# A change to a kernel

A Trainium2 kernel in raw Bass. Each change is traced through the code before it is run; then its result is given, and at the end why.

## The inputs

From the reference program:

~~~python
kernel_name = 'mk_seq_preln_d1_jaxref_r8_18ed53'
~~~

The reference program's inputs, by name, type and shape:

~~~text
L0_attn_x: float32 [4, 512, 128]
L0_attn_W_kqv: float32 [128, 384]
L0_attn_m: float32 [16, 1, 1]
L0_ffn_Wqkv: float32 [6, 128, 3072]
L0_ffn_q_scale: float32 [6, 64]
L0_ffn_k_scale: float32 [6, 64]
L0_ffn_Wo: float32 [6, 1024, 128]
L0_ffn_ln_g: float32 [6, 128]
L0_ffn_ln_b: float32 [6, 128]
L0_ffn_W1: float32 [6, 128, 682]
L0_ffn_b1: float32 [6, 682]
L0_ffn_W2: float32 [6, 341, 128]
L0_ffn_b2: float32 [6, 128]
~~~

## The kernel

This version passes the check below. Parts that the changes do not touch are left out, as marked.

~~~python
from contextlib import ExitStack
import numpy as np
import concourse.bass as bass
from concourse import mybir
F32 = mybir.dt.float32
F32R = mybir.dt.float32r
BF16 = mybir.dt.bfloat16
ALU = mybir.AluOpType
ACT = mybir.ActivationFunctionType
AX_X = mybir.AxisListType.X
P = 128
SEQS, TOK, D = 4, 512, 128
CHUNKS = TOK // P
HEADS = 16
GLOBAL_DIM = D // HEADS
GROUP = 4
SLOT = P // GROUP
MAX_ROW = 3 * GLOBAL_DIM + 4
GROUPS = SEQS * GROUP
STEPS = 2 * CHUNKS
WARM_BURST = 10
WARM_STEP = 1
DEPTH = 6
DIM_HEAD = 64
# ... lines 25 to 31 stand in the diff
NF = len(FFN_TILES)
BODIES = DEPTH * SEQS
HALVES = 2 * BODIES
LN_EPS = 1e-5
MASKED = -1e30
# ... lines 37 to 39 left out
MAX_ROWS = 64
def rotary_constants():
# ... lines 42 to 48 left out
    scale = base[None, :] ** power[:, None]
    scale = np.concatenate([scale, scale], -1).astype(np.float32)
# ... lines 51 to 57 left out
    return np.stack([np.concatenate([x.T, x.T], 0) for x in tables], 1).astype(np.float32)
def shape_constants():
    i = np.arange(P)[:, None]
    causal = np.where(np.arange(P)[None, :] <= i, 0.0, MASKED)
    part = np.arange(P)
    key = np.arange(2 * WINDOW)[None, None, :]
# ... lines 64 to 83 stand in the diff
    blocks = np.concatenate(strips, 1).astype(np.float32)
    eye = np.eye(P, dtype=np.float32)
# ... lines 86 to 93 stand in the diff
    low_q = ((row >= n) & (row < 2 * n)).astype(np.float32)
    low_k = ((row >= 2 * n) & (row < 3 * n)).astype(np.float32)
    real = (row < 3 * n).astype(np.float32)
# ... lines 97 to 107 left out
LOW_Q, LOW_K, SIGN_Q, SIGN_K, M_HI_Q, M_LO_Q, M_HI_K, M_LO_K, C_EPS, C_TINY, C_SHIFT, C_ZERO = range(12)
def build_program(nc, x, w_kqv, m, w_qkv, q_scale, k_scale, w_o, ln_g, ln_b, w_1, b_1, w_2, b_2,
                  rotary, masks, blocks, wide, out):
    with ExitStack() as ctx:
        def sb(name, shape, dt=F32):
            return ctx.enter_context(nc.sbuf_tensor(name, shape, dt))
        def sem(name):
            return ctx.enter_context(nc.semaphore(name))
# ... lines 116 to 132 stand in the diff
            return wide_sb[0:rows, SQUARES + 2 * TOK + i:SQUARES + 2 * TOK + i + 1]
        zero = const(C_ZERO)
        tab_sb = sb("tab_sb", [P, 2 * 4 * TOK])
        scales = sb("scales", [P, 2, DEPTH])
        vecs = sb("vecs", [P, 3, DEPTH])
        b1_sb = sb("b1_sb", [P, 2 * NF, DEPTH])
# ... lines 139 to 178 stand in the diff
        wk_pad = o_feat[:, 1, :]
        add_q = o_feat[:, 2:2 + GROUP, :]
# ... lines 181 to 185 left out
        m_cols = sq_flat[:, 16:16 + 4 * GROUP]
# ... lines 187 to 198 stand in the diff
        o_group = inv_flat[:, 3 * TOK:4 * TOK]
        pt_glob = rot[:].rearrange("p a g i t -> p (a g i t)")[:, 0:3 * GROUP * TOK].rearrange(
            "p (i r q) -> p i r q", i=3, r=GROUP)
# ... lines 202 to 208 stand in the diff
        blocks_sb = blocks_flat.rearrange("p (a b c) -> p a b c", a=3, b=GROUP)
# ... lines 210 to 212 left out
        s_zero = sem("zeroed")
# ... lines 214 to 220 stand in the diff
        p_w1 = sem("pool_w1")
# ... lines 222 to 256 left out
        s_xr = sem("x_shift_loaded")
        s_xc = sem("x_shift_high")
        s_xs = sem("xs_ready")
# ... lines 260 to 266 left out
        s_ln = sem("norm_ln")
        s_r = sem("rnorm")
        s_rd = sem("rnorm_stored")
        s_rb = sem("rnorm_spread")
# ... lines 271 to 277 stand in the diff
        s_nm = sem("max_rows_ready")
        s_st = sem("turned_scores")
        s_e = sem("probs_ready")
        s_sm = sem("sums_ready")
        s_lns = sem("sums_ln")
        s_inv = sem("sums_inverted")
        s_id = sem("inverses_stored")
        s_ib = sem("inverses_spread")
        s_o = sem("attended")
        s_oe = sem("attended_out")
        s_nrm = sem("o_feat_ready")
        f_wo = sem("f_wo")
# ... lines 290 to 304 left out
        f_x = sem("f_x")
# ... lines 306 to 308 left out
        O_BANK, TURN_BANK = bank[6], bank[7]
# ... lines 310 to 318 left out
        PLACE = {step: at for at, step in enumerate(RING)}
# ... lines 320 to 331 left out
        TURNS = turn_order()
        NORMS = [x for x in TURNS if x[0] in "xy"]
        def ring_pair(phase, g, i):
            return ring[PLACE[phase, g, i] % 3]
        F_BANK, N_BANK = bank[6], bank[7]
# ... lines 337 to 344 stand in the diff
            sp.dma_start(x_tok[:], x.rearrange("b (c p) d -> p (b c) d", p=P)).then_inc(s_x, 16)
            sp.dma_start(wide_sb[:], wide).then_inc(s_const, 16)
            sp.dma_start(mask_raw, masks).then_inc(s_const, 16)
# ... lines 348 to 350 left out
            with nc.allow_non_contiguous_dma("sixteen numbers"):
                for r in range(3 * GLOBAL_DIM, 3 * GLOBAL_DIM + 4):
                    sp.dma_start(m_col[r:r + SLOT * (GROUP - 1) + 1:SLOT, :],
# ... lines 354 to 365 stand in the diff
            def load_wo(l):
                sp.dma_start(wo_sb[:], w_o[l, :, :].rearrange("(a p) n -> p a n", p=P)).then_inc(s_wo, 16)
            def load_w1(l, par):
                sp.dma_start(tab_sb[:, par * 4 * TOK:par * 4 * TOK + 2 * FFN], w_1[l, :, :]).then_inc(s_w1, 16)
            def load_w2(l):
                sp.dma_start(w2_sb[:, 0:NF - 1, :], w_2[l, 0:(NF - 1) * P, :].rearrange("(a p) n -> p a n", p=P)
# ... lines 372 to 384 stand in the diff
                    sp.wait_ge(s_rot, m)
                for a in range(2):
                    sp.dma_start(t_sin[a:P - 1 + a:2, :, :], sin_raw[1 - a:P - a:2, :, :]).then_inc(s_swap, 16)
            def store_norms(c, k):
# ... lines 389 to 391 left out
                sp.dma_start(r_rows[k, :, :], r_norm[0:P:SLOT // 2, :]).then_inc(s_rd, 16)
            def spread_norms(c, k):
                if some(c):
                    sp.wait_ge(s_fin, c)
                sp.wait_ge(s_rd, 16 * (c + 1))
# ... lines 397 to 414 stand in the diff
                for a in range(2):
                    n = 2 * g + a
                    nxt = not (last and s == SEQS - 1 and a == 1)
# ... lines 418 to 423 stand in the diff
                            spread_inverses(n - 1, 1 - a)
                        if i == 2 and nxt:
                            spread_norms(2 * n + 2, 0)
# ... lines 427 to 435 stand in the diff
                            sp.wait_ge(f_wo, SEQS * l)
# ... lines 437 to 443 left out
                        if s == 1 and not last and a == 1 and i == 2:
                            sp.wait_ge(s_w1s, l + 1)
                            load_tables(l + 1, 1 - par)
# ... lines 447 to 459 stand in the diff
                load_pair(0, pair)
            with nc.allow_non_contiguous_dma("per-feature parameters, once"):
                for i, src in enumerate((q_scale, k_scale)):
                    cols = src.rearrange("l d -> d l")
                    for h in range(2):
                        base = h * DIM_HEAD
                        for a in range(2):
                            sp.dma_start(scales[base + a:base + DIM_HEAD - 1 + a:2, i, :],
                                         cols[a * DIM_HEAD // 2:(a + 1) * DIM_HEAD // 2, :]).then_inc(s_par, 16)
# ... lines 469 to 478 left out
            sp.dma_start(x_rows, x_flat).then_inc(s_xst, 16)
# ... lines 480 to 489 left out
            for l in range(1, DEPTH - 1):
# ... lines 491 to 497 stand in the diff
                    i = s * CHUNKS + c
                    sp.wait_ge(o_e, i + 1)
                    sp.dma_start(out[s, c * P:(c + 1) * P, :], x_out[:, i, :]).then_inc(s_out, 16)
            sp.wait_ge(s_out, 16 * SEQS * CHUNKS)
# ... lines 502 to 504 left out
        def _(pool):
            pool.memset(m_col[:], 0.0).then_inc(s_zero, 1)
# ... lines 507 to 523 stand in the diff
                dst = rot[:, par, i, :, :]
                pool.tensor_tensor(dst, dst, t_sin[:], ALU.add).then_inc(s_rot, 1)
            def scale_out(n, g, a):
# ... lines 527 to 540 stand in the diff
            def split_w1(l, par):
                pool.wait_ge(s_w1, 16 * (l + 1))
                if some(l):
                    pool.wait_ge(f_h, 2 * NF * SEQS * l)
                raw = tab_sb[:, par * 4 * TOK:par * 4 * TOK + 2 * FFN]
                pool.tensor_tensor(w1_hi[:], raw, zero.to_broadcast([P, 2 * FFN]), ALU.add).then_inc(p_w1, 1)
                pool.wait_ge(p_w1, l + 1)
                pool.tensor_tensor(w1_lo[:], raw, w1_hi[:].bitcast(F32), ALU.subtract).then_inc(s_w1s, 1)
            def scale_tables(l, par):
                pool.wait_ge(s_traw, 16 * (l + 1))
                tables = tab_sb[:, par * 4 * TOK:(par + 1) * 4 * TOK].rearrange("p (i t) -> p i t", i=4)
                for k in range(2):
                    one = pool.tensor_tensor(tables[:, k:4:2, :], tables[:, k:4:2, :],
                                             scales[:, k, bass.ds(l, 1)].unsqueeze(2).to_broadcast([P, 2, TOK]), ALU.mult)
                one.then_inc(s_tab, 1)
            def body(l, s, par, first, last):
                g = SEQS * l + s
                for a in range(2):
                    n = 2 * g + a
                    nxt = not (last and s == SEQS - 1 and a == 1)
                    for i in range(4):
                        if nxt:
# ... lines 563 to 568 stand in the diff
                        if a == 0 and not (last and s == SEQS - 1):
# ... lines 570 to 576 left out
            def split_group(g, k):
                j = 2 * g + k
                pool.wait_ge(a_hi, j + 1)
                pool.tensor_tensor(part_hi[:], part_hi[:], (add_q, add_k)[k][:, g % GROUP, :], ALU.add).then_inc(a_mix, 1)
# ... lines 581 to 603 left out
        def _(pe):
            def three(dst, lhs, rhs, stop=True):
                (lh, ll), (rh, rl) = lhs, rhs
                pe.matmul(dst, lh, rh, start=True, stop=False)
                pe.matmul(dst, lh, rl, start=False, stop=False)
                return pe.matmul(dst, ll, rh, start=False, stop=True)
# ... lines 610 to 753 left out
            def project(g, a, par, i):
# ... lines 755 to 762 left out
                for k in range(2):
                    mm = three(bank[k][:], (w_hi[:, k, pair, :], w_lo[:, k, pair, :]), xs)
                mm.then_inc(s_p, 1)
            def norm2(n, c):
                pe.wait_ge(s_sq, 4 * n + 2 * c + 2)
                if c == 0:
                    pe.wait_ge(s_ve, 4 * n + 2)
                else:
                    pe.wait_ge(s_ve, 4 * n + 4)
                for t in range(4):
                    mm = pe.matmul(N_BANK[SLOT * t:SLOT * (t + 1), :], in_head, sq[:, t // 2, t % 2, :],
                                   start=True, stop=True)
                mm.then_inc(s_n2, 1)
# ... lines 776 to 786 stand in the diff
                    if some(n):
                        pe.wait_ge(s_nm, n)
# ... lines 789 to 801 stand in the diff
                if some(n):
                    pe.wait_ge(s_oe, 2 * n - 1 + u)
                dst = ring[1 + u]
# ... lines 805 to 807 left out
                for pair in range(2):
                    for i in range(CHUNKS):
                        for c in range(4):
                            for h in range(2):
                                rows = slice(DIM_HEAD * h, DIM_HEAD * (h + 1))
                                w = 4 * i + c
                                skip = WINDOW if w == 0 else 0
                                at = pair * 2 * P + i * 2 * WINDOW
                                q0, k0 = 2 * WINDOW * w + 1, 2 * WINDOW * (w - 1) + 1 + 2 * skip
                                mm = pe.matmul(dst[SLOT * c:SLOT * (c + 1), h, at + skip:at + 2 * WINDOW],
# ... lines 818 to 820 left out
                mm.then_inc(s_s, 1)
            def turn_max(n, last):
                pe.wait_ge(s_mx, 2 * n + 2)
# ... lines 824 to 876 stand in the diff
                def out_proj(half):
                    def run():
                        if half == 0:
                            pe.wait_ge(s_nrm, 4 * (f + 1))
                            pe.wait_ge(s_wo, 16 * (l + 1))
                            pe.wait_ge(f_x, f + 1)
                        for a in range(4 * half, 4 * half + 4):
                            mm = pe.matmul(F_BANK[:], wo_sb[:, a, :], o_feat[:, a, :], start=(a == 0),
                                           stop=(a == PAIRS - 1), skip_group_check=True)
                        if half == 1:
                            mm.then_inc(f_wo, 1)
                    return run
                def mean():
# ... lines 890 to 894 left out
                def up(i):
                    def run():
                        at, n = FFN_TILES[i % NF]
                        off = at + (FFN if i < NF else 0)
                        if i == 0:
                            pe.wait_ge(f_ylo, f + 1)
                            pe.wait_ge(s_w1s, l + 1)
                        else:
                            pe.wait_ge(f_he, 2 * NF * f + i)
                        three(F_BANK[0:n, :], (w1_hi[:, off:off + n], w1_lo[:, off:off + n]), (y_hi, y_lo)
                              ).then_inc(f_h, 1)
                    return run
                def down():
                    pe.wait_ge(f_he, 2 * NF * (f + 1))
                    pe.wait_ge(s_w2, 32 * (l + 1))
                    for j, (_, n) in enumerate(FFN_TILES):
                        mm = pe.matmul(F_BANK[:], w2_sb[0:n, j, :], gates[0:n, j, :], start=(j == 0),
                                       stop=(j == NF - 1))
                    mm.then_inc(f_w2, 1)
# ... lines 914 to 917 left out
            def body(g, par, new=True, old=True, last=False):
                mine = ffn_parts(g - 1) if new else {}
                late = ffn_parts(g - 2) if old else {}
                for a in range(2):
# ... lines 922 to 948 left out
                    turned_scores(n, a, 0)
                    if a == 0:
                        late.get("down", nothing)()
# ... lines 952 to 957 stand in the diff
                        mine.get("wo0", nothing)()
                    else:
                        mine.get("g0", nothing)()
# ... lines 961 to 967 stand in the diff
                    else:
                        mine.get("g1", nothing)()
                    attend_local(n, a, 1)
                    if a == 1:
                        mine.get("g2", nothing)()
# ... lines 973 to 1004 left out
        def _(act):
# ... lines 1006 to 1080 left out
            def squares(n, i):
# ... lines 1082 to 1085 left out
                act.activation(sq[:, i % 2, :, :], ring[0][:], ACT.Square).then_inc(s_sq, 1)
            def rnorm(c):
# ... lines 1088 to 1090 left out
                act.activation(r_norm[:], N_BANK[:], ACT.Ln, bias=const(C_TINY), scale=float(2 ** NORM_SHIFT)
                               ).then_inc(s_ln, 1)
                act.wait_ge(s_ln, c + 1)
                act.activation(r_norm[:], r_norm[:], ACT.Exp, bias=const(C_SHIFT), scale=-0.5).then_inc(s_r, 1)
            def value_out(n, a, t):
                act.wait_ge(s_v, 4 * n + t + 1)
                if t == 0 and some(n - 1):
                    act.wait_ge(s_o, n - 1)
                act.activation(v_sb[:, a, t * TOK:(t + 1) * TOK], N_BANK[:], ACT.Copy).then_inc(s_ve, 1)
# ... lines 1100 to 1120 stand in the diff
                    act.wait_ge(f_cen, f + 1)
                    act.activation(sq_f, x_cen, ACT.Square).then_inc(f_sq, 1)
                def rstd_f_():
                    act.wait_ge(f_var, f + 1)
                    act.activation(rstd_f, F_BANK[:], ACT.Ln, bias=const(C_EPS)).then_inc(f_ln, 1)
                    act.wait_ge(f_ln, f + 1)
                    act.activation(rstd_f, rstd_f, ACT.Exp, scale=-0.5).then_inc(f_rstd, 1)
# ... lines 1128 to 1149 left out
            def body(g, new=True, old=True, first=False, last=False):
                mine = ffn_parts(g - 1) if new else {}
                late = ffn_parts(g - 2) if old else {}
                for a in range(2):
# ... lines 1154 to 1179 left out
                    exps(n, 0)
                    if not end:
# ... lines 1182 to 1193 stand in the diff
                squares(0, i)
# ... lines 1195 to 1210 left out
        def _(dve):
# ... lines 1212 to 1323 left out
            def rope(g, a, i):
# ... lines 1325 to 1332 left out
                at = (l % 2) * 4 * TOK
                both = ring[0][:].rearrange("p a t -> p (a t)")
# ... lines 1335 to 1341 stand in the diff
                dve.wait_ge(s_rb, 32 * (2 * n + c + 1))
                dve.wait_ge(s_rot, 4 * n + 2 * c + 2)
                dst = rot[:, a, 2 * c:2 * c + 2, :, :].rearrange("p g i t -> p (g i) t")
# ... lines 1345 to 1427 left out
                        mine.get("mid", nothing)()
# ... lines 1429 to 1435 stand in the diff
            body(0, new=False, old=False)
            body(1, old=False)
            for g in range(2, BODIES - 1):
# ... lines 1439 to 1468 left out
~~~

## The check

Each version is built for the chip and then run in the instruction-level simulator with its race detector on. The run must end, and the outputs must be finite and agree with the reference within bounds. A version can fail by a data race, a semaphore race, a deadlock, NaN or inf, wrong values, a read of memory that it has not written, or a refusal by the build. The simulator fills memory that was never written with NaN and refuses most reads of bytes that still belong to an earlier tile.

## Change 1, to the kernel above

~~~diff
--- before.py
+++ after.py
@@ -25,7 +25,9 @@
 INNER = HEADS * DIM_HEAD
 PAIRS = INNER // P
 WINDOW = 32
-BLOCKS = TOK // WINDOW
+KEYS = 64
+SPAN = KEYS + WINDOW
+STRIPS = TOK // P
 QK_SCALE = 8.0
 FFN = int(D * 4 * 2 / 3)
 FFN_TILES = [(j * P, min(P, FFN - j * P)) for j in range(-(-FFN // P))]
@@ -64,20 +66,15 @@
     query = (part % WINDOW)[:, None, None]
     window = (4 * np.arange(CHUNKS)[None, :, None] + (part // WINDOW)[:, None, None])
     by_query = np.where((key >= query) & (key <= query + WINDOW) & ((window > 0) | (key >= WINDOW)), 0.0, MASKED)
-    token = np.arange(TOK)[None, :]
-    own = np.arange(WINDOW)[:, None]
-    by_key = np.zeros((P, TOK))
-    for e in range(2):
-        ahead = (token - WINDOW * e) % (2 * WINDOW) - own
-        by_key[WINDOW * e:WINDOW * (e + 1)] = np.where((ahead >= 0) & (ahead <= WINDOW) & (token >= WINDOW * e),
-                                                       0.0, MASKED)
-    pick = np.zeros((P, 2, 2, P))
-    for e in range(2):
-        for h in range(2):
-            for k in range(WINDOW):
-                pick[WINDOW * e + k, e, h, k::WINDOW] = 1.0
-            for pair in range(GROUP):
-                pick[MAX_ROWS + 4 * (pair // 2) + 2 * h + pair % 2, e, h, WINDOW * pair:WINDOW * (pair + 1)] = 1.0
+    ahead = np.arange(SPAN)[None, :] - np.arange(KEYS)[:, None]
+    by_key = np.zeros((P, STRIPS, SPAN))
+    by_key[0:KEYS] = np.where((ahead >= 0) & (ahead <= WINDOW), 0.0, MASKED)[:, None, :]
+    by_key = by_key.reshape(P, -1)
+    pick = np.zeros((P, 8, P))
+    for head in range(8):
+        for c in range(2):
+            pick[np.arange(KEYS), head, KEYS * c + np.arange(KEYS)] = 1.0
+            pick[MAX_ROWS + SLOT * c + head, head, KEYS * c:KEYS * (c + 1)] = 1.0
     masks = np.concatenate([by_query.reshape(P, -1), np.eye(P), by_key, pick.reshape(P, -1)], 1).astype(np.float32)
     strips = [np.tile(a.reshape(GROUP, SLOT, P).transpose(1, 0, 2).reshape(SLOT, -1), (GROUP, 1))
               for a in (np.eye(P), causal, causal.T)]
@@ -86,8 +83,8 @@
     mean = np.full((P, P), 1.0 / D, np.float32)
     col = np.arange(SLOT)[None, :]
     in_head = (part[:, None] // DIM_HEAD == col // (SLOT // 2)).astype(np.float32)
-    in_pair = (part[:, None] // SLOT == col // (SLOT // GROUP)).astype(np.float32)
-    squares = np.concatenate([eye, mean, in_head, in_pair], 1)
+    in_part = [np.repeat(part[:, None] // KEYS == c, SLOT, 1).astype(np.float32) for c in range(2)]
+    squares = np.concatenate([eye, mean, in_head] + in_part, 1)
     row = np.arange(P) % SLOT
     n = GLOBAL_DIM
     pos = np.arange(TOK, dtype=np.float32)[None, :]
@@ -116,17 +113,18 @@
         ring = [ctx.enter_context(nc.psum_tensor(f"ring{i}", [P, 2, 512], F32)) for i in range(3)]
         bank = [ring[i // 2][:, i % 2, :] for i in range(6)]
         bank += [ctx.enter_context(nc.psum_tensor(f"bank{i}", [P, 512], F32))[:, :] for i in (6, 7)]
-        MASKS = 2 * P + P + TOK + 4 * P
+        MASKS = 2 * P + P + STRIPS * SPAN + 8 * P
         mask_sb = sb("mask_sb", [P, MASKS], BF16)
         query_mask = mask_sb[:, 0:2 * P]
         eye16 = mask_sb[:, 2 * P:3 * P]
-        warm16 = key_rows = mask_sb[:, 3 * P:3 * P + TOK]
-        pick = [[mask_sb[0:MAX_ROWS + 8, 3 * P + TOK + (2 * e + h) * P:3 * P + TOK + (2 * e + h + 1) * P]
-                 for h in range(2)] for e in range(2)]
-        SQUARES = 2 * P + 2 * SLOT
+        warm16 = mask_sb[:, 3 * P:3 * P + TOK]
+        key_rows = mask_sb[:, 3 * P:3 * P + STRIPS * SPAN]
+        MAX_END = MAX_ROWS + SLOT + 8
+        pick = [mask_sb[0:MAX_END, 3 * P + STRIPS * SPAN + i * P:3 * P + STRIPS * SPAN + (i + 1) * P] for i in range(8)]
+        SQUARES = 2 * P + 3 * SLOT
         wide_sb = sb("wide_sb", [P, SQUARES + 2 * TOK + 12])
         eye, mean_w = (wide_sb[:, i * P:(i + 1) * P] for i in range(2))
-        in_head, in_pair = (wide_sb[:, 2 * P + i * SLOT:2 * P + (i + 1) * SLOT] for i in range(2))
+        in_head, in_low, in_high = (wide_sb[:, 2 * P + i * SLOT:2 * P + (i + 1) * SLOT] for i in range(3))
         q_pos = wide_sb[:, SQUARES:SQUARES + TOK]
         k_pos = wide_sb[:, SQUARES + TOK:SQUARES + 2 * TOK]
         def const(i, rows=P):
@@ -139,40 +137,36 @@
         m_col = sb("m_col", [P, GROUP])
         x_tok = sb("x_tok", [P, SEQS * CHUNKS, D])
         state = sb("state", [P, SEQS * TOK])
-        w_hi = sb("w_hi", [P, 2, PAIRS, P], F32R)
-        w_lo = sb("w_lo", [P, 2, PAIRS, P], F32R)
-        wv_sb = sb("wv_sb", [P, PAIRS, P])
-        w_raw = sb("w_raw", [P, 2, 2, P])
+        w_hi = sb("w_hi", [P, 3, PAIRS, P], F32R)
+        w_lo = sb("w_lo", [P, 3, PAIRS, P], F32R)
+        w_raw = sb("w_raw", [P, 2, 3, P])
         wo_sb = sb("wo_sb", [P, PAIRS, D])
         w1_hi = sb("w1_hi", [P, 2 * FFN], F32R)
         w1_lo = sb("w1_lo", [P, 2 * FFN], F32R)
         w2_sb = sb("w2_sb", [P, NF, D])
         xs_parts = sb("xs_parts", [P, 4, TOK], F32R)
         x_flat = x_tok[:].rearrange("p c d -> p (c d)")
-        x_shift = x_flat[:, 0:2 * TOK].rearrange("p (a t) -> p a t", a=2)
+        x_shift, r_norm, inv_sums, x_mid = (x_flat[:, i * TOK:(i + 1) * TOK] for i in range(4))
         v_sb = sb("v_sb", [P, 2, GROUP * TOK])
         sq = sb("sq", [P, 2, 2, TOK])
         sin_raw = sb("sin_raw", [P, 2, TOK])
-        raw = [sin_raw[:], x_flat[:, 2 * TOK:4 * TOK].rearrange("p (a t) -> p a t", a=2)]
         t_sin = sb("t_sin", [P, 2, TOK])
         rot = sb("rot", [P, 2, GROUP, 2, TOK])
         x_out = rot[:].rearrange("p a g i t -> p (a g i t)")[:, 0:SEQS * TOK].rearrange("p (c d) -> p c d", d=D)
         rot16 = rot[:].bitcast(BF16)
-        probs = sb("probs", [P, 2, 2, TOK])
+        probs = sb("probs", [P, 2, GROUP, STRIPS * SPAN])
         r_all = sb("r_all", [P, 4, TOK])
-        r_norm = sb("r_norm", [P, TOK])
         neg_max = sb("neg_max", [P, 2 * 4 * CHUNKS], BF16)
-        inv_all = sb("inv_all", [P, 2, GROUP, TOK // 2])
-        inv_sums = sb("inv_sums", [P, TOK // 2])
+        inv_all = sb("inv_all", [P, GROUP, TOK])
         o_feat = sb("o_feat", [P, PAIRS, TOK])
         gates = sb("gates", [P, NF, TOK])
-        x_mid = sb("x_mid", [P, TOK])
         y_parts = sb("y_parts", [P, 2, TOK], F32R)
         y_hi, y_lo = y_parts[:, 0, :], y_parts[:, 1, :]
         x_sh = gates[:, 0, :]
         sq_f = y_f = gates[:, 1, :]
         rstd_f, x_cen = q_pos, k_pos
-        mask_raw = gates[:].rearrange("p a t -> p (a t)")[:, 0:MASKS]
+        rot_flat = rot[:].rearrange("p a g i t -> p (a g i t)")
+        mask_raw = rot_flat[:, 12 * TOK:12 * TOK + MASKS]
         blocks_raw = state[:, 0:3 * TOK]
         wkqv_sb = sin_raw[:, 0, 0:3 * P]
         wq_pad = o_feat[:, 0, :]
@@ -187,12 +181,12 @@
         stats = sq_flat[:, TOK:TOK + CHUNKS * 6].rearrange("p (c k) -> p c k", k=6)
         mean_var = sq_flat[:, 2 * TOK:2 * TOK + CHUNKS * 2].rearrange("p (c k) -> p c k", k=2)
         rstd = sq_flat[:, 3 * TOK:3 * TOK + CHUNKS]
-        x_nrm = x_mid[:, :].rearrange("p (c d) -> p c d", c=CHUNKS)
-        probs_flat = probs[:].rearrange("p a b t -> p (a b) t")
+        x_nrm = rot_flat[:, 15 * TOK:16 * TOK].rearrange("p (c d) -> p c d", c=CHUNKS)
+        probs_flat = probs[:].rearrange("p a b t -> p (a b t)")[:, 0:4 * TOK].rearrange("p (a t) -> p a t", a=4)
         xn_t = [probs_flat[:, 0, :], probs_flat[:, 1, :]]
         part_hi = probs_flat[:, 2, :]
         scaled = probs_flat[:, 3, :]
-        inv_flat = inv_all[:].rearrange("p a b t -> p (a b t)")
+        inv_flat = inv_all[:].rearrange("p a t -> p (a t)")
         v_slots = [[o_feat[:, 6, :], o_feat[:, 7, :], gates[:, 0, :], gates[:, 1, :]],
                    [t_sin[:, 0, :], t_sin[:, 1, :], gates[:, 2, :], inv_flat[:, 0:TOK]]]
         row_max = inv_flat[:, TOK:3 * TOK].rearrange("p (b c k) -> p b c k", b=2, c=CHUNKS)
@@ -202,7 +196,7 @@
         ka = [w1_hi[:, 0:TOK], w1_lo[:, 0:TOK], y_hi, y_lo]
         x_rows = nc.dram_tensor("x_rows", (P, SEQS * TOK), F32, kind="Internal").ap()
         r_rows = nc.dram_tensor("r_rows", (2, 8, TOK), F32, kind="Internal").ap()
-        inv_rows = nc.dram_tensor("inv_rows", (2, 2 * 8, TOK // 2), F32, kind="Internal").ap()
+        inv_rows = nc.dram_tensor("inv_rows", (2, 8, TOK), F32, kind="Internal").ap()
         g_inv = sb("g_inv", [P, CHUNKS, GROUP])
         o_glob = v_sb[:, 0, 0:TOK].rearrange("p (c d) -> p c d", c=CHUNKS)
         blocks_flat = v_sb[:, 1, 0:3 * GROUP * P // 2].bitcast(BF16)
@@ -214,7 +208,6 @@
         s_x = sem("x_loaded")
         s_raw = [sem(f"qk_raw{i}_loaded") for i in range(2)]
         s_w = sem("qk_split")
-        s_wv = sem("v_weights_loaded")
         s_xst = sem("x_stored")
         s_xre = sem("x_reloaded")
         p_hi = sem("pool_hi")
@@ -271,7 +264,6 @@
         s_fin = sem("qk_final")
         s_v = sem("v_projected")
         s_ve = sem("v_out")
-        s_cp = sem("qk_out")
         s_s = sem("rounded_scores")
         s_mx = sem("max_ready")
         s_tm = sem("max_turned")
@@ -337,8 +329,8 @@
         HALF = D // 2
         def some(value):
             return not (isinstance(value, int) and value <= 0)
-        def queries(j, e):
-            return min(2 * WINDOW, TOK - WINDOW * j)
+        def queries(b):
+            return min(SPAN, TOK - KEYS * b)
         block = ctx.enter_context(nc.Block())
         @block.sync
         def _(sp):
@@ -354,12 +346,8 @@
                                  m.rearrange("(g h) a b -> h (g a b)", g=GROUP)).then_inc(s_const, 16)
             def load_pair(l, pair):
                 sp.dma_start(w_raw[:, pair % 2, :, :],
-                             w_qkv[l, :, :].rearrange("d (t n) -> d t n", t=3)[:, 0:2, pair * P:(pair + 1) * P]
+                             w_qkv[l, :, :].rearrange("d (t n) -> d t n", t=3)[:, :, pair * P:(pair + 1) * P]
                              ).then_inc(s_raw[pair % 2], 16)
-            def load_values(l, a):
-                at = 2 * INNER + a * INNER // 2
-                sp.dma_start(wv_sb[:, 4 * a:4 * a + 4, :],
-                             w_qkv[l, :, at:at + INNER // 2].rearrange("d (p n) -> d p n", p=4)).then_inc(s_wv, 16)
             def load_tables(l, par):
                 sp.dma_start(tab_sb[:, par * 4 * TOK:(par + 1) * 4 * TOK], rotary.rearrange("p i t -> p (i t)")
                              ).then_inc(s_traw, 16)
@@ -372,13 +360,12 @@
                              ).then_inc(s_w2, 16)
                 sp.dma_start(w2_sb[0:FFN_TILES[-1][1], NF - 1, :], w_2[l, (NF - 1) * P:FFN, :]).then_inc(s_w2, 16)
             def shifted_input(g, s):
-                if some(g - 1):
-                    sp.wait_ge(s_v, PAIRS * (g - 1))
-                    sp.wait_ge(s_xs, g - 1)
+                if some(g):
+                    sp.wait_ge(s_xs, g)
                 sp.wait_ge(f_x, 1 if g < SEQS else g - 2)
                 at = s * TOK
-                sp.dma_start(x_shift[0:HALF, s % 2, :], state[0:HALF, at:at + TOK]).then_inc(s_xr, 16)
-                sp.dma_start(x_shift[HALF:P, s % 2, 1:TOK], state[HALF:P, at:at + TOK - 1]).then_inc(s_xr, 16)
+                sp.dma_start(x_shift[0:HALF, :], state[0:HALF, at:at + TOK]).then_inc(s_xr, 16)
+                sp.dma_start(x_shift[HALF:P, 1:TOK], state[HALF:P, at:at + TOK - 1]).then_inc(s_xr, 16)
             def swap_halves(m):
                 sp.wait_ge(s_sin, m + 1)
                 if some(m):
@@ -397,18 +384,18 @@
                 for h in range(2):
                     sp.dma_start(r_all[DIM_HEAD * h:DIM_HEAD * (h + 1), :, :],
                                  r_rows[k, h:8:2, :].partition_broadcast(DIM_HEAD)).then_inc(s_rb, 16)
-            def store_inverses(n, a):
-                sp.wait_ge(s_inv, n + 1)
-                if some(n - 1):
+            def store_inverses(n, a, u):
+                sp.wait_ge(s_inv, 2 * n + u + 1)
+                if u == 0 and some(n - 1):
                     sp.wait_ge(s_ib, 32 * (n - 1))
-                sp.dma_start(inv_rows[a, :, :], inv_sums[0:P:8, :]).then_inc(s_id, 16)
+                sp.dma_start(inv_rows[a, 4 * u:4 * u + 4, :], inv_sums[0:P:SLOT, :]).then_inc(s_id, 16)
             def spread_inverses(n, a):
                 if some(n):
                     sp.wait_ge(s_nrm, 2 * n)
-                sp.wait_ge(s_id, 16 * (n + 1))
+                sp.wait_ge(s_id, 32 * (n + 1))
                 for h in range(2):
-                    sp.dma_start(inv_all[DIM_HEAD * h:DIM_HEAD * (h + 1), :, :, :].rearrange("p a b t -> p (a b) t"),
-                                 inv_rows[a, 8 * h:8 * h + 8, :].partition_broadcast(DIM_HEAD)).then_inc(s_ib, 16)
+                    sp.dma_start(inv_all[DIM_HEAD * h:DIM_HEAD * (h + 1), :, :],
+                                 inv_rows[a, h:8:2, :].partition_broadcast(DIM_HEAD)).then_inc(s_ib, 16)
             def body(l, s, par, first, last):
                 g = SEQS * l + s
                 l_next = l + 1 if s == SEQS - 1 and not last else None
@@ -418,6 +405,8 @@
                     for i in range(4):
                         if i == 2 and nxt:
                             store_norms(2 * n + 2, 0)
+                        if i == 3:
+                            store_inverses(n, a, 0)
                         if nxt:
                             swap_halves(4 * n + 4 + i)
                         if i == 0 and not (first and s == 0 and a == 0):
@@ -427,9 +416,6 @@
                         if a == 0 and i == 2 and not (last and s == SEQS - 1):
                             shifted_input(g + 1, (s + 1) % SEQS)
                         if l_next is not None:
-                            if i == 0:
-                                sp.wait_ge(s_v, 8 * SEQS * l + 28 + 4 * a)
-                                load_values(l_next, a)
                             sp.wait_ge(s_w, PAIRS * l_next + 4 * a + i - 1)
                             load_pair(l_next, 4 * a + i)
                         if s == 0 and not first and a == 1 and i == 0:
@@ -447,13 +433,11 @@
                     if nxt:
                         store_norms(2 * n + 3, 1)
                         spread_norms(2 * n + 3, 1)
-                    store_inverses(n, a)
+                    store_inverses(n, a, 1)
             def layer(l, par, first=False, last=False):
                 for s in range(SEQS):
                     body(l, s, par, first, last)
             load_tables(0, 0)
-            load_values(0, 0)
-            load_values(0, 1)
             for pair in range(PAIRS):
                 if pair >= 2:
                     sp.wait_ge(s_w, pair - 1)
@@ -491,7 +475,7 @@
                 layer(l, l % 2)
             layer(DEPTH - 1, 1, last=True)
             spread_inverses(HALVES - 1, 1)
-            sp.wait_ge(s_st, 2 * HALVES)
+            sp.wait_ge(s_st, 4 * HALVES)
             sp.dma_start(x_out.rearrange("p c d -> p (c d)"), x_rows).then_inc(s_xre, 16)
             for s in range(SEQS):
                 for c in range(CHUNKS):
@@ -507,17 +491,18 @@
             def split_pair(l, pair):
                 pool.wait_ge(s_raw[pair % 2], 16 * (PAIRS // 2 * l + pair // 2 + 1))
                 hi, lo = w_hi[:, :, pair, :], w_lo[:, :, pair, :]
-                raw = w_raw[:, pair % 2, :, :].rearrange("p t (h a j) -> p t h a j", h=2, a=2)
-                hi, lo = (part.rearrange("p t (h j a) -> p t h a j", h=2, a=2) for part in (hi, lo))
+                raw = w_raw[:, pair % 2, :, :]
+                halves = raw[:, 0:2, :].rearrange("p t (h a j) -> p t h a j", h=2, a=2)
+                hi2, lo2 = (part[:, 0:2, :].rearrange("p t (h j a) -> p t h a j", h=2, a=2) for part in (hi, lo))
                 for a in range(2):
-                    one = pool.tensor_tensor(hi[:, :, :, a, :], raw[:, :, :, a, :],
-                                             zero.unsqueeze(2).unsqueeze(3).to_broadcast([P, 2, 2, DIM_HEAD // 2]), ALU.add)
-                one.then_inc(p_hi, 1)
+                    pool.tensor_tensor(hi2[:, :, :, a, :], halves[:, :, :, a, :],
+                                       zero.unsqueeze(2).unsqueeze(3).to_broadcast([P, 2, 2, DIM_HEAD // 2]), ALU.add)
+                pool.tensor_tensor(hi[:, 2, :], raw[:, 2, :], zero.to_broadcast([P, P]), ALU.add).then_inc(p_hi, 1)
                 pool.wait_ge(p_hi, PAIRS * l + pair + 1)
                 for a in range(2):
-                    one = pool.tensor_tensor(lo[:, :, :, a, :], raw[:, :, :, a, :], hi[:, :, :, a, :].bitcast(F32),
-                                             ALU.subtract)
-                one.then_inc(s_w, 1)
+                    pool.tensor_tensor(lo2[:, :, :, a, :], halves[:, :, :, a, :], hi2[:, :, :, a, :].bitcast(F32),
+                                       ALU.subtract)
+                pool.tensor_tensor(lo[:, 2, :], raw[:, 2, :], hi[:, 2, :].bitcast(F32), ALU.subtract).then_inc(s_w, 1)
             def add(m, par, i):
                 pool.wait_ge(s_cos, m + 1)
                 pool.wait_ge(s_swap, 32 * (m + 1))
@@ -527,14 +512,14 @@
                 pool.wait_ge(s_ib, 32 * (n + 1))
                 pool.wait_ge(s_oe, 2 * n + 2)
                 for u in range(2):
-                    dst = o_feat[:, 4 * a + 2 * u:4 * a + 2 * u + 2, :].rearrange("p g (q t) -> p g q t", q=2)
-                    pool.tensor_tensor(dst, dst, inv_all[:, :, 2 * u:2 * u + 2, :].rearrange("p q g t -> p g q t"),
-                                       ALU.mult).then_inc(s_nrm, 1)
+                    dst = o_feat[:, 4 * a + 2 * u:4 * a + 2 * u + 2, :]
+                    pool.tensor_tensor(dst, dst, inv_all[:, 2 * u:2 * u + 2, :], ALU.mult).then_inc(s_nrm, 1)
             def shifted_parts(g, s):
-                raw, hi, lo = x_shift[:, s % 2, :], xs_parts[:, 2 * (s % 2), :], xs_parts[:, 2 * (s % 2) + 1, :]
+                raw, hi, lo = x_shift, xs_parts[:, 2 * (s % 2), :], xs_parts[:, 2 * (s % 2) + 1, :]
                 pool.wait_ge(s_xr, 32 * (g + 1))
                 if some(g - 1):
                     pool.wait_ge(s_p, PAIRS * (g - 1))
+                    pool.wait_ge(s_v, PAIRS * (g - 1))
                 pool.tensor_tensor(hi, raw, zero.to_broadcast([P, TOK]), ALU.add).then_inc(s_xc, 1)
                 pool.wait_ge(s_xc, g + 1)
                 pool.tensor_tensor(lo, raw, hi.bitcast(F32), ALU.subtract).then_inc(s_xs, 1)
@@ -563,6 +548,7 @@
                             add(4 * n + 4 + i, 1 - a, i)
                         if s == SEQS - 1 and not last:
                             pool.wait_ge(s_p, PAIRS * g + 4 * a + i + 1)
+                            pool.wait_ge(s_v, 4 * (n + 1))
                             split_pair(l + 1, 4 * a + i)
                         if i == 1 and not (first and s == 0 and a == 0):
                             scale_out(n - 1, g, 1 - a)
@@ -776,11 +762,11 @@
             def value_tile(g, a, par, t):
                 n = 2 * g + a
                 if t == 0:
-                    pe.wait_ge(s_wv, 16 * (2 * (g // SEQS) + a + 1))
+                    pe.wait_ge(s_w, PAIRS * (g // SEQS) + 4 * a + 4)
                     if isinstance(n, int) and n == 1:
                         pe.wait_ge(s_ln, 2)
                     elif some(n - 1):
-                        pe.wait_ge(s_lns, n - 1)
+                        pe.wait_ge(s_lns, 2 * n - 2)
                 elif t == 1:
                     pe.wait_ge(s_ve, 4 * n + 1)
                 elif t == 2:
@@ -789,13 +775,13 @@
                     else:
                         pe.wait_ge(s_ln, 1)
                 else:
-                    pe.wait_ge(s_ve, 4 * n + 3)
-                for j in range(4):
-                    for pair in range(GROUP):
-                        at = WINDOW * (4 * t + j)
-                        mm = pe.matmul(N_BANK[SLOT * pair:SLOT * (pair + 1), j * P:(j + 1) * P],
-                                       x_shift[:, par, at:at + WINDOW], wv_sb[:, 4 * a + pair, :], start=True, stop=True)
-                mm.then_inc(s_v, 1)
+                    if some(n):
+                        pe.wait_ge(s_lns, 2 * n - 1)
+                    else:
+                        pe.wait_ge(s_ve, 3)
+                rows = slice(t * P, (t + 1) * P)
+                three(N_BANK[:], (xs_parts[:, 2 * par, rows], xs_parts[:, 2 * par + 1, rows]),
+                      (w_hi[:, 2, 4 * a:4 * a + 4, :], w_lo[:, 2, 4 * a:4 * a + 4, :])).then_inc(s_v, 1)
             def max_scores(n, a, u):
                 if u == 0:
                     pe.wait_ge(s_fin, 2 * n + 2)
@@ -824,53 +810,75 @@
                 if not last:
                     pe.wait_ge(s_ln, 2 * n + 3)
                 else:
-                    pe.wait_ge(s_lns, n)
+                    pe.wait_ge(s_lns, 2 * n)
                 for i in range(CHUNKS):
                     mm = pe.matmul(N_BANK[MAX_ROWS:MAX_ROWS + 8, i * P:(i + 1) * P],
                                    neg_max[:, i:i + 29:CHUNKS], eye16, start=True, stop=True)
                 mm.then_inc(s_tm, 1)
-            def turned_scores(n, a, e):
-                if e == 0:
+            def turned_scores(n, a, u):
+                if u == 0:
                     pe.wait_ge(s_nm, n + 1)
-                dst = ring[1 + e]
-                for h in range(2):
-                    pe.matmul(dst[:, h, :], pick[e][h], key_rows[0:MAX_ROWS + 8, :], start=True, stop=False,
+                else:
+                    pe.wait_ge(s_e, 4 * n + 2)
+                for pair in range(2):
+                    dst = ring[1 + pair]
+                    for h in range(2):
+                        pe.matmul(dst[:, h, 0:STRIPS * SPAN], pick[4 * u + 2 * h + pair], key_rows[0:MAX_END, :],
+                                  start=True, stop=False, skip_group_check=True)
+                    for k in range(STRIPS):
+                        for c in range(2):
+                            at = KEYS * (2 * k + c)
+                            wide_ = queries(2 * k + c)
+                            for h in range(2):
+                                rows = slice(DIM_HEAD * h, DIM_HEAD * (h + 1))
+                                mm = pe.matmul(dst[KEYS * c:KEYS * (c + 1), h, SPAN * k:SPAN * k + wide_],
+                                               rot[rows, a, 2 * u + pair, 1, at:at + KEYS],
+                                               rot[rows, a, 2 * u + pair, 0, at:at + wide_],
+                                               start=False, stop=(k == STRIPS - 1), skip_group_check=True)
+                    mm.then_inc(s_st, 1)
+            def sum_probs(n, u, last):
+                pe.wait_ge(s_e, 4 * n + 2 * u + 2)
+                if u == 0:
+                    if not last:
+                        pe.wait_ge(s_ve, 4 * n + 7)
+                    else:
+                        pe.wait_ge(s_nm, n + 1)
+                else:
+                    if not last:
+                        pe.wait_ge(s_ln, 2 * n + 4)
+                    else:
+                        pe.wait_ge(s_lns, 2 * n + 1)
+                strips = probs[:, u, :, :].rearrange("p i (k s) -> p i k s", s=SPAN)
+                for i in range(GROUP):
+                    dst = N_BANK[SLOT * i:SLOT * (i + 1), :].rearrange("p (k s) -> p k s", s=P)
+                    pe.matmul(dst[:, :, 0:SPAN], in_low, strips[:, i, :, :], start=True, stop=False,
                               skip_group_check=True)
-                for j in range(e, BLOCKS, 2):
-                    at, wide_ = WINDOW * j, queries(j, e)
-                    for pair in range(GROUP):
-                        for h in range(2):
-                            rows = slice(DIM_HEAD * h, DIM_HEAD * (h + 1))
-                            mm = pe.matmul(dst[SLOT * pair:SLOT * (pair + 1), h, at:at + wide_],
-                                           rot[rows, a, pair, 1, at:at + WINDOW], rot[rows, a, pair, 0, at:at + wide_],
-                                           start=False, stop=(j + 2 >= BLOCKS), skip_group_check=True)
-                mm.then_inc(s_st, 1)
-            def sum_probs(n, last):
-                pe.wait_ge(s_e, 2 * n + 2)
-                if not last:
-                    pe.wait_ge(s_ln, 2 * n + 4)
-                else:
-                    pe.wait_ge(s_nm, n + 1)
-                for e in range(2):
-                    for t in range(4):
-                        q = (t % 2) * TOK // 2
-                        mm = pe.matmul(N_BANK[SLOT * t:SLOT * (t + 1), 0:TOK // 2], in_pair,
-                                       probs[:, e, t // 2, q:q + TOK // 2], start=(e == 0), stop=(e == 1))
+                for i in range(GROUP):
+                    dst = N_BANK[SLOT * i:SLOT * (i + 1), :].rearrange("p (k s) -> p k s", s=P)
+                    pe.matmul(dst[:, :, KEYS:P], in_high, strips[:, i, :, 0:KEYS], start=False, stop=False,
+                              skip_group_check=True)
+                for i in range(GROUP):
+                    dst = N_BANK[SLOT * i:SLOT * (i + 1), :].rearrange("p (k s) -> p k s", s=P)
+                    mm = pe.matmul(dst[:, 1:STRIPS, 0:WINDOW], in_high, strips[:, i, 0:STRIPS - 1, KEYS:SPAN],
+                                   start=False, stop=True, skip_group_check=True)
                 mm.then_inc(s_sm, 1)
-            def attend_local(n, a, e):
-                if e == 0:
+            def attend_local(n, a, turn):
+                if turn == 0:
                     pe.wait_ge(s_ve, 4 * (n + 1))
-                for j in range(e, BLOCKS, 2):
-                    at, wide_ = WINDOW * j, queries(j, e)
-                    for pair in range(GROUP):
-                        for h in range(2):
-                            keys = slice(SLOT * pair, SLOT * (pair + 1))
-                            col = P * j + DIM_HEAD * h
-                            mm = pe.matmul(bank[2 + pair][DIM_HEAD * h:DIM_HEAD * (h + 1), at:at + wide_],
-                                           v_sb[keys, a, col:col + DIM_HEAD], probs[keys, e, h, at:at + wide_],
-                                           start=(e == 0 and j == 0), stop=(e == 1 and j == BLOCKS - 1),
-                                           skip_group_check=True)
-                if e == 1:
+                for u in range(2):
+                    for k in range(STRIPS):
+                        for c in range(2):
+                            pair = c if turn == 0 else 1 - c
+                            at, wide_ = KEYS * (2 * k + c), queries(2 * k + c)
+                            keys = slice(KEYS * c, KEYS * (c + 1))
+                            for h in range(2):
+                                col = TOK * k + P * (2 * u + pair) + DIM_HEAD * h
+                                mm = pe.matmul(ring[1 + u][DIM_HEAD * h:DIM_HEAD * (h + 1), pair, at:at + wide_],
+                                               v_sb[keys, a, col:col + DIM_HEAD],
+                                               probs[keys, u, 2 * pair + h, SPAN * k:SPAN * k + wide_],
+                                               start=(turn == 0 and k == 0), stop=(turn == 1 and k == STRIPS - 1),
+                                               skip_group_check=True)
+                if turn == 1:
                     mm.then_inc(s_o, 1)
             def ffn_parts(f):
                 l = f // SEQS
@@ -952,6 +960,7 @@
                     if not end:
                         value_tile(gn, an, parn, 2)
                     turned_scores(n, a, 1)
+                    sum_probs(n, 0, end)
                     if not end:
                         project(gn, an, parn, 3)
                     if a == 0:
@@ -961,7 +970,7 @@
                     if not end:
                         value_tile(gn, an, parn, 3)
                         norm2(n + 1, 1)
-                    sum_probs(n, end)
+                    sum_probs(n, 1, end)
                     attend_local(n, a, 0)
                     if a == 0:
                         mine.get("wo1", nothing)()
@@ -1100,21 +1109,27 @@
             def max_rows(n):
                 act.wait_ge(s_tm, n + 1)
                 if some(n):
-                    act.wait_ge(s_st, 2 * n)
-                act.activation(key_rows[MAX_ROWS:MAX_ROWS + 8, :], N_BANK[MAX_ROWS:MAX_ROWS + 8, :], ACT.Copy
-                               ).then_inc(s_nm, 1)
-            def exps(n, e):
-                act.wait_ge(s_st, 2 * n + e + 1)
-                if e == 0 and some(n):
-                    act.wait_ge(s_o, n)
-                act.activation(probs[:, e, :, :], ring[1 + e][:], ACT.Exp).then_inc(s_e, 1)
-            def invert_sums(n):
-                act.wait_ge(s_sm, n + 1)
-                if some(n):
-                    act.wait_ge(s_id, 16 * n)
-                act.activation(inv_sums[:], N_BANK[:, 0:TOK // 2], ACT.Ln).then_inc(s_lns, 1)
-                act.wait_ge(s_lns, n + 1)
-                act.activation(inv_sums[:], inv_sums[:], ACT.Exp, scale=-1.0).then_inc(s_inv, 1)
+                    act.wait_ge(s_st, 4 * n)
+                turned = N_BANK[MAX_ROWS:MAX_ROWS + 8, :].rearrange("p (k s) -> p k s", s=P)
+                low = key_rows[MAX_ROWS:MAX_ROWS + 8, :].rearrange("p (k s) -> p k s", s=SPAN)
+                high = key_rows[MAX_ROWS + SLOT:MAX_END, :].rearrange("p (k s) -> p k s", s=SPAN)
+                act.activation(low, turned[:, :, 0:SPAN], ACT.Copy)
+                act.activation(high[:, :, 0:KEYS], turned[:, :, KEYS:P], ACT.Copy)
+                act.activation(high[:, 0:STRIPS - 1, KEYS:SPAN], turned[:, 1:STRIPS, 0:WINDOW], ACT.Copy).then_inc(s_nm, 1)
+            def exps(n, u):
+                for pair in range(2):
+                    act.wait_ge(s_st, 4 * n + 2 * u + pair + 1)
+                    if u == 0 and pair == 0 and some(n):
+                        act.wait_ge(s_o, n)
+                    act.activation(probs[:, u, 2 * pair:2 * pair + 2, :], ring[1 + pair][:, :, 0:STRIPS * SPAN], ACT.Exp
+                                   ).then_inc(s_e, 1)
+            def invert_sums(n, u):
+                act.wait_ge(s_sm, 2 * n + u + 1)
+                if some(2 * n + u):
+                    act.wait_ge(s_id, 16 * (2 * n + u))
+                act.activation(inv_sums, N_BANK[:], ACT.Ln).then_inc(s_lns, 1)
+                act.wait_ge(s_lns, 2 * n + u + 1)
+                act.activation(inv_sums, inv_sums, ACT.Exp, scale=-1.0).then_inc(s_inv, 1)
             def ffn_parts(f):
                 l = f // SEQS
                 def square_f():
@@ -1182,12 +1197,13 @@
                         value_out(n + 1, 1 - a, 2)
                         squares(n + 1, 3)
                     exps(n, 1)
+                    invert_sums(n, 0)
                     if a == 1:
                         mine.get("g0", nothing)()
                     if not end:
                         value_out(n + 1, 1 - a, 3)
                         rnorm(2 * n + 3)
-                    invert_sums(n)
+                    invert_sums(n, 1)
                     if a == 1:
                         mine.get("g1", nothing)()
             for i in range(4):
@@ -1335,7 +1351,7 @@
                 dve.tensor_tensor(sin_raw[:].rearrange("p a t -> p (a t)"), both,
                                   tab_sb[:, at + 2 * TOK:at + 4 * TOK], ALU.mult).then_inc(s_sin, 1)
                 if i == 0 and some(n - 1):
-                    dve.wait_ge(s_st, 2 * n - 2)
+                    dve.wait_ge(s_st, 4 * n - 4)
                 dve.tensor_tensor(rot[:, a, i, :, :].rearrange("p a t -> p (a t)"), both,
                                   tab_sb[:, at:at + 2 * TOK], ALU.mult).then_inc(s_cos, 1)
             def final(n, a, c):
@@ -1429,7 +1445,7 @@
             dve.wait_ge(s_par, 16 * PARAM_LOADS)
             dve.wait_ge(a_state, SEQS)
             dve.wait_ge(s_xst, 16)
-            dve.memset(x_shift[HALF:P, :, 0:1], 0.0).then_inc(f_x, 1)
+            dve.memset(x_shift[HALF:P, 0:1], 0.0).then_inc(f_x, 1)
             for i in range(4):
                 rope(0, 0, i)
             final(0, 0, 0)
~~~

### Trace

1. The hunks, in order.
- Constants: KEYS=64, SPAN=96, STRIPS=4; BLOCKS goes.
- `by_key` becomes [P,4,96]; `pick` becomes [P,8,P].
- `in_pair` becomes `in_low`, `in_high`; SQUARES=352, MASKS=1792.
- Buffers: `w_hi/w_lo/w_raw` gain a third (value) plane and `wv_sb` goes. `probs` is [P,2,4,384]. `x_shift`, `r_norm`, `inv_sums`, `x_mid` become the four quarters of `x_flat`. `mask_raw` and `x_nrm` move into `rot`.
- `inv_rows` is (2,8,TOK); `s_wv` and `s_cp` go.
- SP, PE, ACT and DVE get new counts: s_st 4 per half, s_e 4, s_lns/s_inv/s_sm/s_id two events each.

2. Space. `w_*` adds 8192+1024 and drops 4096 (+5120). Mask +768, wide +128, probs +4096, and r_norm, inv_sums, x_mid give back 5120, so the growth is 4992 bytes. Sum of the printed declarations: tab 16384; scales, vecs, b1, m_col 280; mask 3584; wide 5552; x_tok and state 16384; w 27648; wo 4096; w1 5456; w2 1536; xs 8192; v 16384; sq 8192; sin and t_sin 8192; rot 32768; probs 12288; r_all 8192; neg_max 64; inv_all 8192; o_feat 16384; gates 6144; y 4096; g_inv 48. Total 210056. The Trainium skill, on the SBUF page, gives about 208 KiB (212992) usable on trn2. It fits.

3. Masks. Block b=2k+c has keys 64b..64b+63 and queries 64b..64b+95; `ahead` in 0..32 matches `by_query`. `pick[..., head, KEYS*c+k]` copies key row k for both c. Rows 64+head serve c=0 and rows 96+head serve c=1. Rows 72..95 are zero in both operands. The head number 4u+2h+pair equals the old row 4*(pair//2)+2h+pair%2.

4. `max_rows`. Low takes turned[k,0:96]. High takes turned[k,64:128] and turned[k+1,0:32]. Is `high[3,64:96]` unwritten? `by_key` is zero for rows from 64 on, so the mask load supplied 0 there. The exponent is finite, and no sum or attend reads it with nonzero weight: block 7 has queries=64, and the last sum matmul takes strips 0..2. Overwrite guard: `act.wait_ge(s_st, 4 * n)` covers all four groups of half n-1.

5. `turned_scores`. The pick matmul, start=True, writes [128,0:384] of each bank, setting every bit. Later writes accumulate. Row tile h writes bank h only, so two row tiles never share a bank concurrently. For u=1, `s_e` ≥ 4n+2 means both u=0 exps have read ring[1] and ring[2]. For u=0, the chain s_mx, s_tm, s_nm frees them.

6. `sum_probs`. In quadrant i, start clears the bank and columns 0:96 of each strip are set. The `in_high` matmul adds in 64:96 and overwrites 96:128, whose bits are clear. The last adds to 0:32 of strips 1..3. This follows the per quadrant × column rule of the Trainium skill's PSUM page. Every query gets both its blocks.

7. `attend_local`. Turn 0 has bank pair=c, turn 1 has 1-c, so row tiles c=0 and c=1 always target different banks. Could a start erase a partial sum? It is set only at turn 0, k=0, the first write of each bank × half h. Pair 0: turn 0 writes 0..95, 128..223 and so on; turn 1 adds 64..159 and so on. Pair 1 is the mirror. Coverage is 0..511. Exps of u=1 are read first, since `sum_probs(n,1)` waits s_e ≥ 4n+4. V column TOK*k+P*(2u+pair)+64h matches tile t=k of the new `value_tile`.

8. N_BANK handoffs for half n, next half n+1. Value tile 2 → s_ve 4n+7 → sum(n,0) → s_lns 2n+1 → value tile 3 (`2*n'-1` = 2n+1) → norm2 → s_ln 2n+4 → sum(n,1) → s_lns 2n+2 → next tile 0 (`2*n'-2` with n'=n+2). Closed. At n'=0, tile 3 waits s_ve 3; at n'=1, tile 0 waits s_ln 2. At the end: s_nm, then s_lns 2n+1; `turn_max` waits s_lns 2n.

9. Cycle check. PE after turned(n,1): sum(n,0) needs s_e 4n+2 and s_ve 4n+7, both issued on ACT before `squares(n+1,3)`. Then project 3, squares 3, exps(n,1), invert(n,0), value_out 3, which needs tile 3, which needs s_lns 2n+1, already given. SP's new stop at i==3 needs s_inv 2n+1. That depends on project 3, which needs swaps and norms SP issued at i≤2. No cycle in the printed lines.

10. Weights. `split_pair(l+1, 4a+i)` overwrites w[:,:,4a+i] after s_p and s_v ≥ 4(n+1). Half n's value tiles ran during half n-1, so those reads are finished. Value tile waits s_w = 8l+4a+4, all four pairs. Those come one half earlier on Pool: no deadlock. `w_raw` slots are held by s_w as before. The removed `load_values` takes its s_v wait with it, and no reader of `wv_sb` remains.

11. `xs_parts` is now read by value tiles. `shifted_parts` adds s_v ≥ 8(g-1) beside s_p, covering g-2's eight tiles. `x_shift` is single and read only by Pool; SP waits s_xs ≥ g before refilling. Value tiles used to lean on project's wait for x_shift; that line, and the call order in 922 to 948, are left out.

12. Inverses. Rows 0:P:32 give i=2*pair+h, stored at 4u+i. `h:8:2` then returns pairs 0..3 for h, matching `inv_all[:, 2u:2u+2]`. `inv_sums` is rewritten after s_id ≥ 16(2n+u), with each store chained to the next, so the shared count is unambiguous. DRAM rows are reused after s_ib 32(n-1).

13. Aliases. The quarters of `x_flat` are disjoint. The first x_shift fill waits f_x, and DVE raises that after s_xst; projections and so rnorm follow it. `rot` reuse: s_st ≥ 4n-4 covers half n-2. `pt_glob` ends at 12*TOK, where `mask_raw` begins; the mask occupies 6144..7935.

14. `x_nrm` starts at 7680, so columns 7680..7935 overlap `mask_raw`. Can normalised input land before the mask is converted? rstd would need C_EPS from `wide_sb`, loaded under the same s_const as the mask. The converter and its wait are left out, so this stays open.

15. Operands: ACT writes SBUF bf16 from PSUM. Moving operand [128,4,128] against out [128,512] has equal counts, and the plane is contiguous. N=512 fills one bank.

16. Weighing: no printed line gives a fault. The riskiest new access is N_BANK shared by two sums and four value tiles, closed by `pe.wait_ge(s_lns, 2 * n - 1)`. The residual risk is the step 14 overlap in the startup code. The forecast is a pass.

Verdict before the run: it passes the check (chance of passing: 77 in 100).

### Result

The version failed with a data race.

~~~text
PsumBankConflict: PSUM bank conflict (core 0): PE WRITE(ring1) and the earlier PE WRITE(ring1) both use PSUM bank 3, partitions 0-31, and nothing orders them: the earlier instruction is PE instruction #3423 and engine PE is only synchronized with PE instructions through #3396. PSUM collision: two Tensor Engine matmuls from different row tiles (stationary operands at SBUF partitions 64 and 0, tiling mode 64x64) write the same PSUM bank quadrant (partitions 0-63 and 0-63) without ordering. The PE array runs different row tiles of one tiling mode concurrently; on trn2 this is NRT error 1004 (PSUM_COLLISION) at 4 or more fp32 columns per matmul and silently wrong sums at 1-2 columns.
Prior Instruction I-7743 :  PE Matmult out=[dt.float32@ring1_set+960:[[1024, 64], [1, 64]]] in=[dt.float32@probs_set+197664:[[3072, 64], [1, 64]], dt.float32@v_sb_set+263808:[[4096, 64], [1, 64]]] start_tensor_calc=False stop_tensor_calc=False tile_size=(64, 64) tile_position=(64, 0) 
Current Instruction I-7761 :  PE Matmult out=[dt.float32@ring1_set+512:[[1024, 64], [1, 96]]] in=[dt.float32@probs_set+768:[[3072, 64], [1, 96]], dt.float32@v_sb_set+128:[[4096, 64], [1, 64]]] start_tensor_calc=False stop_tensor_calc=False tile_size=(64, 64) tile_position=(0, 0) 
~~~

## Trying a fix

The message names two `attend_local` writes to the second bank of ring1, partitions 0-63. The prior one, at +960 (512+448) from row tile 64, is turn 0, u=0, k=3, c=1, h=0: `pair = c` gives pair 1. The current one, at +512 from row tile 0, is turn 1, u=0, k=0, c=0, h=0: `1 - c` gives pair 1 again. Between them stand one h=1 matmul and sixteen for u=1, with no wait. Step 7 separated the tiles within a turn but missed the boundary, where each bank changes row tile. The line `pair = c if turn == 0 else 1 - c` set this off. Both key blocks must add into each bank, so turn 1 must wait for turn 0's last matmul. The printed score matmuls keep row tile h on bank h.

~~~diff
--- before.py
+++ after.py
@@ -276,4 +276,5 @@
         s_id = sem("inverses_stored")
         s_ib = sem("inverses_spread")
+        s_first_turn = sem("attended_first_turn")
         s_o = sem("attended")
         s_oe = sem("attended_out")
@@ -866,4 +867,6 @@
                 if turn == 0:
                     pe.wait_ge(s_ve, 4 * (n + 1))
+                else:
+                    pe.wait_ge(s_first_turn, n + 1)
                 for u in range(2):
                     for k in range(STRIPS):
@@ -879,6 +882,5 @@
                                                start=(turn == 0 and k == 0), stop=(turn == 1 and k == STRIPS - 1),
                                                skip_group_check=True)
-                if turn == 1:
-                    mm.then_inc(s_o, 1)
+                mm.then_inc((s_first_turn, s_o)[turn], 1)
             def ffn_parts(f):
                 l = f // SEQS
~~~

The last matmul of turn 0 raises `s_first_turn` once per half, and turn 1 waits for n + 1. Matmuls complete in program order, so that increment covers both row tiles and all four banks. PE waits only on work it has already issued, so no cycle arises, and the next increment follows the wait. One semaphore is added where the change dropped two. The risk is a fault hidden later, in left-out ordering around `xs_parts` or the reused quarters. A pass is likely. Chance of passing: 77 in 100.

The patched version passed the check.

The simulator passed the patched version, which has not been run on a chip. The pass confirms a cure: a completion wait parts the turns. It gives up overlap across that boundary where the work between the turns is absent. "so turn 1 must wait for turn 0's last matmul" is too strong: ring[1]'s writes need only turn 0's u=0 matmuls finished, so a mark per u would also do.

## Why change 1 failed

The rule is in the message and in the Trainium skill's PSUM page: different row tiles of one tiling mode may not write one bank and quadrant at the same time. Before the change each 32-row tile kept its own bank in both passes, through `bank[2 + pair]` with keys at `SLOT * pair`. Chip harm is unclear: overlap raises error 1004, but matmuls start and complete in program order and 17 lie between this pair.

The trace in hindsight. Step 7 went wrong: "Turn 0 has bank pair=c, turn 1 has 1-c, so row tiles c=0 and c=1 always target different banks." That holds inside one turn only. The step went on to use the exchange of banks for accumulation ("turn 1 adds 64..159") without asking what separates the turns. The failing `attend_local` shows no increment after turn 0, since only `if turn == 1:` raises `s_o`, and no wait at the start of turn 1. With `mine = ffn_parts(g - 1) if new else {}`, the call between the turns at `a == 0`, `mine.get("wo1", nothing)()`, is empty where `new` is false.

Step 14 left the overlap of `x_nrm` and `mask_raw` open. The patched version keeps that layout and passes, so the check finds no fault in it. Step 16 was false: "no printed line gives a fault", while the printed `attend_local` holds this one, and the risk it named, N_BANK, is not where the run failed. In step 2, `g_inv` takes 64 bytes, 4 by 4 fp32 values, not 48, so the listed tensors come to 210072, which still fits. In step 6, "Every query gets both its blocks" is loose: queries 32 to 63 of a block, and the first 32 tokens, belong to one block only.

To carry over. When row-tiled matmuls of one tiling mode swap PSUM banks between phases to stay apart within each phase, check also the boundary: the last write by one row tile and the first by the other into the same bank and quadrant need a completion wait or an explicit drain, including in bodies where the work between them is absent.
